# A change to a kernel

A Trainium2 kernel in Tile for eight cores. Each change is traced through the code before it is run; then its result is given, and at the end why.

## The inputs

From the reference program:

~~~python
kernel_name = 'mk_adaln_ffn_d2_seqx_r4_a8d453'
~~~

The reference program's inputs, by name, type and shape, before any split over the cores:

~~~text
x: bfloat16 [16, 256, 256]
cond_1024: bfloat16 [16, 256]
L0_cond_router_W: bfloat16 [512, 8]
L0_cond_router_bias: bfloat16 [8]
L0_cond_w1: bfloat16 [256, 512]
L0_cond_w3: bfloat16 [256, 512]
L0_cond_w2: bfloat16 [512, 256]
L0_cond_W1e: bfloat16 [8, 256, 256]
L0_cond_W2e: bfloat16 [8, 256, 256]
L0_ffn_gamma: bfloat16 [256]
L0_ffn_beta: bfloat16 [256]
L0_ffn_w_q: bfloat16 [2048, 256]
L0_ffn_keys: bfloat16 [8, 64, 2, 128]
L0_ffn_key_in: bfloat16 [4096, 256]
L0_ffn_key_out: bfloat16 [4096, 256]
L1_cond_Wx: bfloat16 [256, 1024]
L1_cond_Wh: bfloat16 [256, 1024]
L1_cond_b: bfloat16 [1024]
L1_ffn_ln1_g: bfloat16 [256]
L1_ffn_ln1_b: bfloat16 [256]
L1_ffn_w_qkv: bfloat16 [256, 768]
L1_ffn_b_qkv: bfloat16 [768]
L1_ffn_w_o: bfloat16 [256, 256]
L1_ffn_b_o: bfloat16 [256]
L1_ffn_ln2_g: bfloat16 [256]
L1_ffn_ln2_b: bfloat16 [256]
L1_ffn_gate_w: bfloat16 [256, 8]
L1_ffn_gate_b: bfloat16 [8]
L1_ffn_W1: bfloat16 [8, 256, 1024]
L1_ffn_b1: bfloat16 [8, 1024]
L1_ffn_W2: bfloat16 [8, 1024, 256]
L1_ffn_b2: bfloat16 [8, 256]
~~~

## The kernel

This version passes the check below. Parts that the changes do not touch are left out, as marked.

~~~python
import concourse.bass as bass
import concourse.tile as tile
from concourse import mybir
from concourse.masks import make_identity
A = mybir.ActivationFunctionType
O = mybir.AluOpType
dt = mybir.dt
AX = mybir.AxisListType
F32, F16, BF = dt.float32, dt.float16, dt.bfloat16
RSQRT2 = 0.7071067811865476
def input_shard_spec():
    ax = ("core_a", "core_b", "hbm")
    return {"x": (ax, None, None), "cond_1024": (ax, None)}
def kernel(tc, ins, outs, dbg=None):
    nc = tc.nc
    out = outs[0]
    P = 128
    mm = nc.tensor.matmul
    V, S, G = nc.vector, nc.scalar, nc.gpsimd
    from contextlib import ExitStack
    es = ExitStack()
    with es:
# ... lines 23 to 30 stand in the diff
            n = 1
            for v in shape[1:]:
                n *= v
            n *= 4 if d in (F32, dt.int32) else 2
            t = ar.tile(shape, d, name=name, offset=reg[0])
            reg[0] += (n + 31) // 32 * 32
            return t
        def big(name, shape=None, d=F32):
            return pb.tile(shape or [P, 512], d, name=name, tag="big")
        xt = at(R1, [P, 4, 256], BF, "xt")
        for s in range(2):
            nc.sync.dma_start(out=xt[64 * s:64 * s + 64, :, :],
                              in_=ins["x"][s, :, :].rearrange("(c t) d -> t c d", c=4))
        vec = cp.tile([80, P], BF, name="vec")
        def rowsof(name):
            return ins[name][:].rearrange("(k p) -> k p", p=P)
# ... lines 47 to 50 left out
        def load(name, src, shape, eng=None, pat=None, reg=None, **kw):
            t = at(reg, shape, BF, name) if reg else cp.tile(shape, BF, name=name)
            a = ins[src]
            a = a[tuple(slice(None) for _ in a.shape)]
            if pat:
                a = a.rearrange(pat, **kw)
            (eng or nc.sync).dma_start(out=t[:], in_=a)
            return t
        rw = load("rw", "L0_cond_router_W", [P, 4, 8], pat="(k p) e -> p k e", p=P)
        rbias = cp.tile([P, 8], BF, name="rbias")
        nc.sync.dma_start(out=rbias[:], in_=ins["L0_cond_router_bias"][:].partition_broadcast(P))
        w1 = load(name="w1", reg=R1, src="L0_cond_w1", shape=[P, 2, 512], pat="(k p) n -> p k n", p=P)
        w3 = load(name="w3", reg=R1, src="L0_cond_w3", shape=[P, 2, 512], pat="(k p) n -> p k n", p=P)
        w1e = load(name="w1e", reg=R1, src="L0_cond_W1e", shape=[P, 16, 256], pat="e (k p) n -> p (e k) n", p=P)
        w2 = load(name="w2", reg=R1, src="L0_cond_w2", shape=[P, 4, 256], pat="(k p) n -> p k n", p=P)
        w2e = load(name="w2e", reg=R1, src="L0_cond_W2e", shape=[P, 16, 256], pat="e (k p) n -> p (e k) n", p=P)
        mark = R2b[0]
        wq = load(name="wq", reg=R2b, src="L0_ffn_w_q", shape=[P, 16, 256], pat="(a p) d -> p a d", p=P)
        ky = load(name="ky", reg=R2b, src="L0_ffn_keys", shape=[P, 8, P], pat="h k q d -> (k q) h d")
        kin = at(R2b, [P, 32, 256], BF, "kin")
        nc.sync.dma_start(out=kin[:], in_=ins["L0_ffn_key_in"][:, :].rearrange("(b p) d -> p b d", p=P))
        kout = at(R2, [P, 32, 256], BF, "kout")
        for hf in range(2):
            nc.sync.dma_start(out=kout[64 * hf:64 * hf + 64, :, :],
                              in_=ins["L0_ffn_key_out"][:, :].rearrange("(x h l) d -> h x l d", h=2, l=32)[hf])
        wx = load("wx", "L1_cond_Wx", [P, 2, 1024], pat="(k p) n -> p k n", p=P)
        wh = load("wh", "L1_cond_Wh", [P, 2, 1024], pat="(k p) n -> p k n", p=P)
        lb = cp.tile([1, 1024], BF, name="lb")
        nc.sync.dma_start(out=lb[:], in_=ins["L1_cond_b"][:].unsqueeze(0))
        wqkv = load(name="wqkv", reg=R1, src="L1_ffn_w_qkv", shape=[P, 2, 768], pat="(k p) n -> p k n", p=P)
        bqkv = at(R1, [1, 768], BF, "bqkv")
        nc.sync.dma_start(out=bqkv[:], in_=ins["L1_ffn_b_qkv"][:].unsqueeze(0))
        wo = load("wo", "L1_ffn_w_o", [P, 2, 256], pat="(k p) n -> p k n", p=P)
        bo = cp.tile([1, 256], BF, name="bo")
        nc.sync.dma_start(out=bo[:], in_=ins["L1_ffn_b_o"][:].unsqueeze(0))
        gw = load("gw", "L1_ffn_gate_w", [P, 2, 8], pat="(k p) e -> p k e", p=P)
        gb = cp.tile([1, 8], BF, name="gb")
        nc.sync.dma_start(out=gb[:], in_=ins["L1_ffn_gate_b"][:].unsqueeze(0))
        b2 = cp.tile([8, 256], BF, name="b2")
        nc.sync.dma_start(out=b2[:], in_=ins["L1_ffn_b2"][:, :])
        idb = cp.tile([P, P], BF, name="idb")
# ... lines 92 to 99 stand in the diff
        G.iota(io[:], pattern=[[1, 64]], base=0, channel_multiplier=0)
        iota3 = at(R2, [P, 64, 64], F16, "iota3")
        V.tensor_copy(out=iota3[:], in_=io[:].unsqueeze(2).broadcast_to([P, 64, 64]))
        iota8 = cp.tile([P, 8], F16, name="iota8")
        V.tensor_copy(out=iota8[:], in_=io[:, 0:8])
        eps = cp.tile([P, 8], F32, name="eps")
        V.memset(eps[:], -0.5)
        selb = at(R1, [8, 8, P], F16, "selb")
        V.tensor_copy(out=selb[:], in_=idh[0:8, 0:8].unsqueeze(2).broadcast_to([8, 8, P]))
        def rsqrt(outap, inap, n):
            t = wk.tile([P, n], F32, name="rs_t", tag="rs_t%d" % n)
            V.tensor_scalar(out=t[:], in0=inap, scalar1=1e-5, scalar2=None, op0=O.add)
            G.tensor_tensor(out=outap, in0=t[:], in1=eps[:, 0:n], op=O.pow)
        vps = big("vps", [P, 80], BF)
        nc.tensor.transpose(vps[:], vec[:], idb[0:80, 0:80])
        vecT = cp.tile([P, 80], F32, name="vecT")
        V.tensor_copy(out=vecT[:], in_=vps[:])
        cnd = cp.tile([P, 2, 2], BF, name="cnd")
        V.tensor_copy(out=cnd[:], in_=vecT[:, 0:4].rearrange("p (s k) -> p k s", s=2))
        condB = cp.tile([P, 2, P], BF, name="condB")
        V.tensor_copy(out=condB[:].rearrange("p k (s t) -> p k s t", s=2),
                      in_=cnd[:].unsqueeze(3).broadcast_to([P, 2, 2, 64]))
        xT = cp.tile([P, 2, 512], BF, name="xT")
        for k in range(2):
            ps = big("xTp", [P, 512], BF)
            for c in range(4):
                nc.tensor.transpose(ps[:, 128 * c:128 * c + 128], xt[:, c, 128 * k:128 * k + 128], idb[:])
            V.tensor_copy(out=xT[:, k, :], in_=ps[:])
        rps = big("rps", [P, 4, 8])
        for c in range(4):
            for k in range(2):
                mm(rps[:, c, :], lhsT=xT[:, k, 128 * c:128 * c + 128], rhs=rw[:, k, :], start=(k == 0), stop=False)
            for k in range(2):
                mm(rps[:, c, :], lhsT=condB[:, k, :], rhs=rw[:, 2 + k, :], start=False, stop=(k == 1))
        rs = w1p.tile([P, 4, 8], F32, name="rs")
        S.activation(rs[:], rps[:], A.Sigmoid)
        rsel = w1p.tile([P, 4, 8], F32, name="rsel")
        V.tensor_tensor(out=rsel[:], in0=rs[:], in1=rbias[:].unsqueeze(1).broadcast_to([P, 4, 8]), op=O.add)
        rmx = w1p.tile([P, 4, 8], F32, name="rmx")
        for c in range(4):
            V.max(out=rmx[:, c, :], in_=rsel[:, c, :])
        msk = w1p.tile([P, 4, 8], F32, name="msk")
        V.tensor_tensor(out=msk[:], in0=rsel[:], in1=rmx[:, :, 1:2].broadcast_to([P, 4, 8]), op=O.is_ge)
        rg = w1p.tile([P, 4, 8], F32, name="rg")
        V.tensor_tensor(out=rg[:], in0=rs[:], in1=msk[:], op=O.mult)
        den = w1p.tile([P, 4], F32, name="den")
        V.tensor_reduce(out=den[:], in_=rg[:], op=O.add, axis=AX.X)
        flag = w1p.tile([P, 4], F32, name="flag")
        V.tensor_scalar(out=flag[:], in0=den[:], scalar1=1e-9, scalar2=None, op0=O.is_gt)
        rcp = w1p.tile([P, 4], F32, name="rcp")
        V.tensor_scalar(out=rcp[:], in0=den[:], scalar1=1e-9, scalar2=None, op0=O.add)
        V.reciprocal(out=rcp[:], in_=rcp[:])
        V.tensor_tensor(out=rcp[:], in0=rcp[:], in1=flag[:], op=O.mult)
        V.tensor_scalar(out=flag[:], in0=flag[:], scalar1=-0.5, scalar2=0.5, op0=O.mult, op1=O.add)
        V.tensor_tensor(out=rg[:], in0=rg[:], in1=rcp[:].unsqueeze(2).broadcast_to([P, 4, 8]), op=O.mult)
        V.tensor_tensor(out=msk[:], in0=msk[:], in1=flag[:].unsqueeze(2).broadcast_to([P, 4, 8]), op=O.mult)
        comb = w1p.tile([P, 4, 8], F16, name="comb")
        V.tensor_tensor(out=comb[:], in0=rg[:], in1=msk[:], op=O.add)
# ... lines 158 to 161 left out
        V.tensor_copy(out=combT[:], in_=cps[:])
# ... lines 163 to 178 left out
        for e in range(8):
# ... lines 180 to 183 left out
            for m in range(2):
                hp = big("hp")
                for k in range(2):
                    mm(hp[:], lhsT=w1e[:, 2 * e + k, 128 * m:128 * m + 128], rhs=xT[:, k, :], start=(k == 0), stop=(k == 1))
                ge = ges[m % 2]
                S.activation(ge[:], hp[:], A.Gelu)
                V.tensor_tensor(out=hex_[:, 2 * e + m, :], in0=ge[:], in1=cbs[:], op=O.mult)
        xc = cp.tile([P, 2, 512], F16, name="xc")
        st = w1p.tile([P, 2, 6], F32, name="st")
        mv = w1p.tile([P, 2, 2], F32, name="mv")
        xcf = at(R1, [P, 2, 512], F32, "xcf")
        for m in range(2):
            y = big("yc")
            for k in range(4):
                mm(y[:], lhsT=w2[:, k, 128 * m:128 * m + 128], rhs=hsh[:, k, :], start=(k == 0), stop=False)
            for k in range(16):
                mm(y[:], lhsT=w2e[:, k, 128 * m:128 * m + 128], rhs=hex_[:, k, :], start=False, stop=(k == 15))
            S.activation(xcf[:, m, :], y[:], A.Copy, scale=1.0 / 3.0)
            V.bn_stats(out=st[:, m, :], in_=xcf[:, m, :])
            V.bn_aggr(out=mv[:, m, :], in_=st[:, m, :])
            V.tensor_copy(out=xc[:, m, :], in_=xcf[:, m, :])
        allmv = w1p.tile([P, 8, 4], F32, name="allmv")
        mvs = w1p.tile([P, 4], F32, name="mvs")
        V.tensor_copy(out=mvs[:], in_=mv[:].rearrange("p a b -> p (a b)"))
        with tc.collective(replica_groups=[list(range(8))], shared_outs=[allmv[:]], sems=1) as cc:
            (recv,) = cc.sems
            cc.remote_dma_broadcast_einops(allmv[:], mvs[:], remote_sem=recv, repeat="R p f -> S p R f")
            cc.wait_inc(recv, 16, acquire=[allmv[:]])
        mu = w1p.tile([P, 4], F32, name="mu")
        V.tensor_reduce(out=mu[:], in_=allmv[:].rearrange("p r f -> p f r"), op=O.add, axis=AX.X)
        V.tensor_scalar(out=mu[:], in0=mu[:], scalar1=0.125, scalar2=None, op0=O.mult)
        dm = w1p.tile([P, 8, 4], F32, name="dm")
        V.tensor_tensor(out=dm[:], in0=allmv[:], in1=mu[:].unsqueeze(1).broadcast_to([P, 8, 4]), op=O.subtract)
        V.tensor_tensor(out=dm[:], in0=dm[:], in1=dm[:], op=O.mult)
        vm = w1p.tile([P, 4], F32, name="vm")
        V.tensor_reduce(out=vm[:], in_=dm[:].rearrange("p r f -> p f r"), op=O.add, axis=AX.X)
        var = w1p.tile([P, 2], F32, name="var")
        V.scalar_tensor_tensor(out=var[:], in0=vm[:, 0:4:2], scalar=0.125, in1=mu[:, 1:4:2], op0=O.mult, op1=O.add)
        bsc = w1p.tile([P, 2], F32, name="bsc")
        rsqrt(bsc[:], var[:], 2)
        V.tensor_tensor(out=bsc[:], in0=bsc[:], in1=vecT[:, 4:6], op=O.mult)
        bof = w1p.tile([P, 2], F32, name="bof")
        V.tensor_tensor(out=bof[:], in0=mu[:, 0:4:2], in1=bsc[:], op=O.mult)
        V.tensor_tensor(out=bof[:], in0=vecT[:, 6:8], in1=bof[:], op=O.subtract)
        xn = at(R2, [P, 2, 512], F16, "xn")
        for m in range(2):
            V.tensor_scalar(out=xn[:, m, :], in0=xcf[:, m, :], scalar1=bsc[:, m:m + 1], scalar2=bof[:, m:m + 1], op0=O.mult, op1=O.add)
        kyT = at(R2b, [P, 8, P], BF, "kyT")
        kp = big("kyp", [P, 8, P], BF)
        for h in range(8):
            nc.tensor.transpose(kp[:, h, :], ky[:, h, :], idb[:])
        V.tensor_copy(out=kyT[:], in_=kp[:])
        M = at(R2, [P, 2, 1024], F16, "M")
        for q in range(2):
            for kt in range(2):
                mp = big("mp", [P, 8, 64])
                for h in range(8):
# ... lines 241 to 246 stand in the diff
            for b8 in range(4):
                kp2 = big("kp2", [P, 8, P], BF)
                for j in range(8):
# ... lines 250 to 258 stand in the diff
        Y = at(R2b, [P, 64, 64], F16, "Y")
        Wd = at(R2b, [P, 32, P], F16, "Wd")
        H = at(R2b, [P, 32, P], F16, "Hd")
        def peer(c):
            cs = slice(128 * c, 128 * c + 128)
            sv = wk.tile([P, 2, 8, 8], F32, name="sv")
            si = wk.tile([P, 2, 8, 8], dt.uint16, name="si")
            for q in range(2):
                sp = big("sp")
                for k in range(2):
                    mm(sp[:], lhsT=xn[:, k, cs], rhs=M[:, k, 512 * q:512 * q + 512], start=(k == 0), stop=(k == 1))
                for h in range(8):
                    V.max(out=sv[:, q, h, :], in_=sp[:, 64 * h:64 * h + 64])
                    V.max_index(out=si[:, q, h, :], in_max=sv[:, q, h, :], in_values=sp[:, 64 * h:64 * h + 64])
            gr = w1p.tile([P, 8, 8, 8], F32, name="gr")
            V.tensor_tensor(out=gr[:], in0=sv[:, 0].unsqueeze(3).broadcast_to([P, 8, 8, 8]),
                            in1=sv[:, 1].unsqueeze(2).broadcast_to([P, 8, 8, 8]), op=O.add)
            tv = wk.tile([P, 8, 8], F32, name="tv")
            ti = wk.tile([P, 8, 8], dt.uint16, name="ti")
            grf = gr[:].rearrange("p h a b -> p h (a b)")
            for h in range(8):
                V.max(out=tv[:, h, :], in_=grf[:, h, :])
                V.max_index(out=ti[:, h, :], in_max=tv[:, h, :], in_values=grf[:, h, :])
            td = wk.tile([P, 8, 8], F32, name="td")
            V.tensor_tensor(out=td[:], in0=tv[:], in1=tv[:, :, 0:1].broadcast_to([P, 8, 8]), op=O.subtract)
            e0 = wk.tile([P, 8, 8], F32, name="e0")
            e1 = wk.tile([P, 8, 8], F32, name="e1")
            S.activation(e0[:], td[:], A.Sigmoid)
            S.activation(e1[:], td[:], A.Sigmoid, scale=-1.0)
            V.reciprocal(out=e1[:], in_=e1[:])
            V.tensor_tensor(out=e0[:], in0=e0[:], in1=e1[:], op=O.mult)
            zz = wk.tile([P, 8], F32, name="zz")
# ... lines 291 to 297 stand in the diff
            V.tensor_scalar(out=ab[:, 0, :], in0=tif, scalar1=3, scalar2=None, op0=O.logical_shift_right)
            V.tensor_scalar(out=ab[:, 1, :], in0=tif, scalar1=7, scalar2=None, op0=O.bitwise_and)
            sif = wk.tile([P, 2, 8, 8], F16, name="sif")
            V.tensor_copy(out=sif[:], in_=si[:])
            oh = w1p.tile([P, 2, 8, 8, 8], F16, name="oh")
            for q in range(2):
                V.tensor_tensor(out=oh[:, q].rearrange("p h j a -> p (h j) a"),
                                in0=ab[:, q, :].unsqueeze(2).broadcast_to([P, 64, 8]),
                                in1=iota8[:].unsqueeze(1).broadcast_to([P, 64, 8]), op=O.is_equal)
                V.tensor_tensor(out=oh[:, q], in0=oh[:, q],
                                in1=sif[:, q].unsqueeze(2).broadcast_to([P, 8, 8, 8]), op=O.mult)
                with nc.allow_low_precision(reason="small integers are exact"):
                    V.tensor_reduce(out=pk[:, q, :], in_=oh[:, q].rearrange("p h j a -> p (h j) a"), op=O.add, axis=AX.X)
            pT = wk.tile([P, 3, 64], F16, name="pT")
            for s in range(2):
                ss = slice(64 * s, 64 * s + 64)
                pp = big("pp", [P, 3, 64])
# ... lines 315 to 323 stand in the diff
                    wp = big("wp", [P, 16, 32])
                    for t in range(16):
                        tt = 16 * g + t
                        for hf in range(2):
                            mm(wp[64 * hf:64 * hf + 64, t, :], lhsT=X[ss, :, tt], rhs=Y[ss, 32 * hf:32 * hf + 32, tt],
# ... lines 329 to 343 stand in the diff
                    mm(up[:, m, :], lhsT=kout[:, l, 128 * m:128 * m + 128], rhs=H[:, l, :], start=(l == 0), stop=(l == 31))
            V.tensor_tensor(out=x1T[:, :, cs], in0=up[:], in1=xT[:, :, cs], op=O.add)
            for hf in range(2):
                xp = big("xp", [P, 4, P])
                for j in range(4):
                    m = gm[4 * hf + j]
                    for k in range(2):
                        mm(xp[:, j, :], lhsT=wx[:, k, 128 * m:128 * m + 128], rhs=x1T[:, k, cs], start=(k == 0), stop=False)
                    mm(xp[:, j, :], lhsT=lb[:, 128 * m:128 * m + 128], rhs=onesb[:], start=False, stop=True)
# ... lines 353 to 378 stand in the diff
                    for k in range(2):
# ... lines 380 to 396 stand in the diff
        V.tensor_copy(out=l1b[:], in_=vecT[:, 10:12])
        for k in range(2):
            V.tensor_scalar(out=wg[:, k, :], in0=wqkv[:, k, :], scalar1=vecT[:, 8 + k:9 + k], scalar2=None, op0=O.mult)
            mm(bp[0][:], lhsT=l1b[:, k:k + 1], rhs=wqkv[:, k, 0:512], start=(k == 0), stop=(k == 1))
            mm(bp[1][:], lhsT=l1b[:, k:k + 1], rhs=wqkv[:, k, 512:768], start=(k == 0), stop=(k == 1))
        brow = cp.tile([1, 768], F16, name="brow")
        V.tensor_tensor(out=brow[:, 0:512], in0=bp[0][:], in1=bqkv[:, 0:512], op=O.add)
# ... lines 404 to 431 stand in the diff
            V.bn_stats(out=st6[:], in_=src)
# ... lines 433 to 439 stand in the diff
            ps = big(name, [P, 2, P], F16)
            for k in range(2):
                nc.tensor.transpose(ps[:, k, :], src[:, 128 * k:128 * k + 128], idh[:])
            if post:
# ... lines 444 to 527 stand in the diff
                mm(ap_[:], lhsT=onT[:, k, :], rhs=wo[:, k, :], start=(k == 0), stop=False)
# ... lines 529 to 540 stand in the diff
            mm(lg[:], lhsT=onesb[:], rhs=gb[:], start=False, stop=True)
            m8 = wk.tile([P, 8], F32, name="m8")
            V.max(out=m8[:], in_=lg[:])
            gk = wk.tile([P, 8], F32, name="gk")
            V.tensor_scalar(out=gk[:], in0=lg[:], scalar1=m8[:, 1:2], scalar2=None, op0=O.is_ge)
            gd = wk.tile([P, 8], F32, name="gd")
            V.tensor_scalar(out=gd[:], in0=lg[:], scalar1=m8[:, 0:1], scalar2=None, op0=O.subtract)
            S.activation(gd[:], gd[:], A.Exp)
            V.tensor_tensor(out=gk[:], in0=gk[:], in1=gd[:], op=O.mult)
            gs = wk.tile([P, 1], F32, name="gs")
            V.tensor_reduce(out=gs[:], in_=gk[:], op=O.add, axis=AX.X)
            V.reciprocal(out=gs[:], in_=gs[:])
            V.tensor_scalar(out=ew[:, c, :], in0=gk[:], scalar1=gs[:], scalar2=None, op0=O.mult)
            ewh = wk.tile([P, 8], F16, name="ewh")
            V.tensor_copy(out=ewh[:], in_=ew[:, c, :])
            ep = big("ep", [8, P], F16)
            nc.tensor.transpose(ep[:], ewh[:], idh[:])
            V.tensor_copy(out=ewT[:, 128 * c:128 * c + 128], in_=ep[:])
# ... lines 559 to 590 stand in the diff
~~~

## The check

Each version is built for the chip and then run in the instruction-level simulator with its race detector on. The run must end, and the outputs must be finite and agree with the reference within bounds. A version can fail by a data race, a semaphore race, a deadlock, NaN or inf, wrong values, a read of memory that it has not written, or a refusal by the build. The simulator fills memory that was never written with NaN and refuses most reads of bytes that still belong to an earlier tile. Tile gives a tile its slot at its first write; tiles of one tag take their slots in the order in which the code first writes them, while other ready work may be reordered; a deadlock over slots is found when the kernel is built.

## Change 1, to the kernel above

~~~diff
--- before.py
+++ after.py
@@ -23,8 +23,7 @@
         cp = es.enter_context(tc.sbuf_pool(name="const", bufs=1))
         wk = es.enter_context(tc.sbuf_pool(name="work", bufs=2))
         w1p = es.enter_context(tc.sbuf_pool(name="work1", bufs=1))
-        pb = es.enter_context(tc.psum_pool(name="pbig", bufs=4))
-        pl = es.enter_context(tc.psum_pool(name="plstm", bufs=1))
+        pb = es.enter_context(tc.psum_pool(name="pbig", bufs=8))
         ar = es.enter_context(tc.sbuf_pool(name="arena", bufs=1))
         R1, R2, R2b = [0], [65536], [65536 + 46 * 1024]
         def at(reg, shape, d, name):
@@ -92,8 +91,6 @@
         make_identity(nc, idb[:])
         idh = cp.tile([P, P], F16, name="idh")
         V.tensor_copy(out=idh[:], in_=idb[:])
-        idf = cp.tile([P, P], F32, name="idf")
-        V.tensor_copy(out=idf[:], in_=idb[:])
         onesb = cp.tile([1, P], BF, name="onesb")
         V.memset(onesb[:], 1.0)
         io = cp.tile([P, 64], dt.int32, name="io")
@@ -241,6 +238,7 @@
                     mm(mp[:, h, :], lhsT=wq[:, q * 8 + h, 128 * kt:128 * kt + 128],
                        rhs=kyT[:, h, :].rearrange("p (k q) -> p q k", q=2)[:, q, :], start=True, stop=True)
                 S.activation(M[:, kt, 512 * q:512 * q + 512], mp[:].rearrange("p a b -> p (a b)"), A.Copy)
+        kin_off = R2[0]
         kinT = at(R2, [P, 2, 4096], BF, "kinT")
         kinW = kinT[:].rearrange("p k (l h x) -> p k l h x", h=2, l=32)
         for kt in range(2):
@@ -250,9 +248,17 @@
                     nc.tensor.transpose(kp2[:, j, :], kin[:, 8 * b8 + j, 128 * kt:128 * kt + 128], idb[:])
                 S.activation(kinW[:, kt, :, :, 16 * b8:16 * b8 + 16],
                              kp2[:].rearrange("p a (y h l) -> p l h (a y)", h=2, l=32), A.Copy)
+        t1all = at([0], [P, 32, 512], F16, "t1all")
+        for l in range(32):
+            gp = big("gp")
+            for k in range(2):
+                mm(gp[:], lhsT=kinT[:, k, 128 * l:128 * l + 128], rhs=xc[:, k, :], start=(k == 0), stop=(k == 1))
+            S.activation(t1all[:, l, :], gp[:], A.Gelu)
+        for w_ in (wx[:, :, 768:1024], wh[:, :, 768:1024], lb[:, 768:1024]):
+            G.tensor_scalar(out=w_, in0=w_, scalar1=2.0, scalar2=None, op0=O.mult)
         x1T = cp.tile([P, 2, 512], F16, name="x1T")
         xW = cp.tile([P, 4, 8, P], F16, name="xW")
-        gm = [2, 3, 6, 7, 0, 1, 4, 5]
+        gm = [2, 3, 0, 1, 6, 7, 4, 5]
         assert R1[0] <= 65536 and R2[0] <= mark and R2b[0] <= mark + 32768, (R1, R2, mark, R2b)
         R2b[0] = mark
         X = at(R2b, [P, 64, 64], F16, "X")
@@ -291,7 +297,7 @@
             V.tensor_reduce(out=zz[:], in_=e0[:], op=O.add, axis=AX.X)
             V.reciprocal(out=zz[:], in_=zz[:])
             pk = wk.tile([P, 3, 64], F16, name="pk")
-            V.scalar_tensor_tensor(out=pk[:, 2, :].rearrange("p (h j) -> p h j", h=8), in0=e0[:], scalar=0.5,
+            V.scalar_tensor_tensor(out=pk[:, 2, :].rearrange("p (h j) -> p h j", h=8), in0=e0[:], scalar=1.0,
                                    in1=zz[:].unsqueeze(2).broadcast_to([P, 8, 8]), op0=O.mult, op1=O.mult)
             ab = wk.tile([P, 2, 64], dt.uint16, name="ab")
             tif = ti[:].rearrange("p h j -> p (h j)")
@@ -315,9 +321,11 @@
                 for j in range(3):
                     mm(pp[ss, j, :], lhsT=pk[ss, j, :], rhs=idh[ss, ss], start=True, stop=True)
                 V.tensor_copy(out=pT[ss], in_=pp[ss])
-            V.tensor_tensor(out=X[:], in0=iota3[:], in1=pT[:, 0, :].unsqueeze(1).broadcast_to([P, 64, 64]), op=O.is_equal)
-            V.tensor_tensor(out=X[:], in0=X[:], in1=pT[:, 2, :].unsqueeze(1).broadcast_to([P, 64, 64]), op=O.mult)
-            V.tensor_tensor(out=Y[:], in0=iota3[:], in1=pT[:, 1, :].unsqueeze(1).broadcast_to([P, 64, 64]), op=O.is_equal)
+            for g in range(8):
+                gs_ = slice(8 * g, 8 * g + 8)
+                V.tensor_tensor(out=X[:, gs_], in0=iota3[:, gs_], in1=pT[:, 0, :].unsqueeze(1).broadcast_to([P, 8, 64]), op=O.is_equal)
+                V.tensor_tensor(out=X[:, gs_], in0=X[:, gs_], in1=pT[:, 2, :].unsqueeze(1).broadcast_to([P, 8, 64]), op=O.mult)
+                V.tensor_tensor(out=Y[:, gs_], in0=iota3[:, gs_], in1=pT[:, 1, :].unsqueeze(1).broadcast_to([P, 8, 64]), op=O.is_equal)
             for s in range(2):
                 ss = slice(64 * s, 64 * s + 64)
                 for g in range(4):
@@ -329,15 +337,8 @@
                                start=True, stop=True, skip_group_check=True)
                     S.activation(Wd[:, :, 64 * s + 16 * g:64 * s + 16 * g + 16].rearrange("p l t -> p t l"), wp[:], A.Copy)
             for g in range(8):
-                gp = big("gp", [P, 4, P])
-                for l in range(4):
-                    for k in range(2):
-                        mm(gp[:, l, :], lhsT=kinT[:, k, 128 * (4 * g + l):128 * (4 * g + l) + 128], rhs=xc[:, k, cs], start=(k == 0), stop=(k == 1))
-                er = wk.tile([P, 4, P], F16, name="er")
-                S.activation(er[:], gp[:], A.Erf, scale=RSQRT2)
-                t1 = wk.tile([P, 4, P], F16, name="t1")
-                V.scalar_tensor_tensor(out=t1[:], in0=er[:], scalar=1.0, in1=gp[:], op0=O.add, op1=O.mult)
-                V.tensor_tensor(out=H[:, 4 * g:4 * g + 4, :], in0=t1[:], in1=Wd[:, 4 * g:4 * g + 4, :], op=O.mult)
+                gl = slice(4 * g, 4 * g + 4)
+                V.tensor_tensor(out=H[:, gl, :], in0=t1all[:, gl, cs], in1=Wd[:, gl, :], op=O.mult)
             up = big("up", [P, 2, P])
             for m in range(2):
                 for l in range(32):
@@ -353,26 +354,25 @@
                 S.activation(xW[:, c, 4 * hf:4 * hf + 4, :], xp[:], A.Copy)
         HT = cp.tile([P, 257, 2, 2], F16, name="HT")
         V.tensor_copy(out=HT[:, 0], in_=cnd[:])
-        D0 = [cp.tile([P, 4, 2], F32, name="D0%d" % i) for i in range(2)]
-        D1 = [cp.tile([P, 4, 2], F32, name="D1%d" % i) for i in range(2)]
+        DD = [cp.tile([P, 24], F32, name="DD%d" % i) for i in range(2)]
         for i in range(2):
-            V.memset(D0[i][:], 0.0)
-        CC = pl.tile([P, 2, 4, 2], F32, name="CC")
+            V.memset(DD[i][:], 0.0)
+            V.memset(DD[i][:, 1:12:3], 1.0)
+            V.memset(DD[i][:, 13:24:3], -0.5)
+        CC = big("CC", [P, 2, 4, 3])
         V.memset(CC[:], 0.0)
-        pF = pl.tile([P, 512], F32, name="pF")
-        pGI = pl.tile([P, 512], F32, name="pGI")
-        pO = pl.tile([P, 512], F32, name="pO")
-        sFO = [cp.tile([P, 2, 4], F32, name="sFO%d" % i) for i in range(2)]
+        pF = big("pF")
+        pGI = big("pGI")
+        pO = big("pO")
+        sF = [cp.tile([P, 4], F32, name="sF%d" % i) for i in range(2)]
+        sO = [cp.tile([P, 4], F32, name="sO%d" % i) for i in range(2)]
         thb = [cp.tile([P, 4], F32, name="th%d" % i) for i in range(2)]
         def lstm_step(t):
             c, tt = t // 64, t % 64
             b = t % 2
             xv = xW[:, c].rearrange("p m (s t) -> p m s t", s=2)[:, :, :, tt]
-            def dst(ps, n):
-                return ps[:, 0:n]
-            mm(pF[:, 0:4].rearrange("p (m s) -> p m s", s=2), lhsT=idh[:], rhs=xv[:, 0:2], start=True, stop=False, skip_group_check=True)
-            mm(pGI[:, 0:8].rearrange("p (m s) -> p m s", s=2), lhsT=idh[:], rhs=xv[:, 2:6], start=True, stop=False, skip_group_check=True)
-            mm(pO[:, 0:4].rearrange("p (m s) -> p m s", s=2), lhsT=idh[:], rhs=xv[:, 6:8], start=True, stop=False, skip_group_check=True)
+            for ps, j0, n in ((pF, 0, 2), (pGI, 2, 4), (pO, 6, 2)):
+                mm(ps[:, 0:2 * n].rearrange("p (m s) -> p m s", s=2), lhsT=idh[:], rhs=xv[:, j0:j0 + n], start=True, stop=False, skip_group_check=True)
             for ps, j0, n in ((pF, 0, 2), (pGI, 2, 4), (pO, 6, 2)):
                 for j in range(n):
                     m = gm[j0 + j]
@@ -380,17 +380,17 @@
                         mm(ps[:, 2 * j:2 * j + 2], lhsT=wh[:, k, 128 * m:128 * m + 128], rhs=HT[:, t, k, :],
                            start=False, stop=(k == 1 and j == n - 1), skip_group_check=True)
                 if ps is pF:
-                    S.activation(sFO[b][:, 0, :], pF[:, 0:4], A.Sigmoid)
-                    V.tensor_tensor(out=D1[b][:, :, 1], in0=CC[:, 1 - b, :, 1], in1=sFO[b][:, 0, :], op=O.mult)
+                    S.activation(sF[b][:], pF[:, 0:4], A.Sigmoid)
+                    V.tensor_tensor(out=DD[b][:, 14:24:3], in0=CC[:, 1 - b, :, 2], in1=sF[b][:], op=O.mult)
                 elif ps is pGI:
-                    S.activation(D1[b][:, :, 0], pGI[:, 0:4], A.Tanh)
-                    S.activation(D0[b][:, :, 1], pGI[:, 4:8], A.Sigmoid)
+                    S.activation(DD[b][:, 2:22].rearrange("p (g x) -> p g x", g=2)[:, :, 0:10:3],
+                                 pGI[:, 0:8].rearrange("p (g x) -> p g x", g=2), A.Sigmoid)
                 else:
-                    S.activation(sFO[b][:, 1, :], pO[:, 0:4], A.Sigmoid)
-            V.tensor_tensor_scan(out=CC[:, b].rearrange("p a b -> p (a b)"), data0=D0[b][:].rearrange("p a b -> p (a b)"),
-                                 data1=D1[b][:].rearrange("p a b -> p (a b)"), initial=0.0, op0=O.mult, op1=O.add)
-            S.activation(thb[b][:], CC[:, b, :, 1], A.Tanh)
-            V.tensor_tensor(out=HT[:, t + 1].rearrange("p k s -> p (k s)"), in0=thb[b][:], in1=sFO[b][:, 1, :], op=O.mult)
+                    S.activation(sO[b][:], pO[:, 0:4], A.Sigmoid)
+            V.tensor_tensor_scan(out=CC[:, b].rearrange("p a b -> p (a b)"), data0=DD[b][:, 0:12],
+                                 data1=DD[b][:, 12:24], initial=0.0, op0=O.mult, op1=O.add)
+            S.activation(thb[b][:], CC[:, b, :, 2], A.Tanh, scale=2.0)
+            V.tensor_tensor(out=HT[:, t + 1].rearrange("p k s -> p (k s)"), in0=thb[b][:], in1=sO[b][:], op=O.mult)
         wg = cp.tile([P, 2, 768], F16, name="wg")
         bp = [big("bp0", [1, 512]), big("bp1", [1, 256])]
         l1b = cp.tile([P, 2], BF, name="l1b")
@@ -404,28 +404,27 @@
         V.tensor_tensor(out=brow[:, 512:768], in0=bp[1][:], in1=bqkv[:, 512:768], op=O.add)
         onesh = cp.tile([1, P], F16, name="onesh")
         V.memset(onesh[:], 1.0)
-        RM = [0]
+        RM = [32768]
         mw1 = load(name="mw1", src="L1_ffn_W1", reg=RM, shape=[P, 16, 1024], pat="e (k p) n -> p (e k) n", p=P)
-        mw2 = load(name="mw2", src="L1_ffn_W2", reg=RM, shape=[P, 64, 256], pat="e (k p) n -> p (e k) n", p=P)
-        for c in range(4):
-            peer(c)
-        if dbg == "x1":
-            return dump(nc, tc, out, x1T)
-        for t in range(256):
-            lstm_step(t)
-        RT = [65536]
+        RK = [kin_off]
         hv = HT[:, 1:257].rearrange("p (c t) k s -> p c k s t", c=4)
-        htok = at(RT, [P, 4, 256], F32, "htok")
-        x1tok = at(RT, [P, 4, 256], F16, "x1tok")
-        qp = at(RT, [P, 4, 16, 32], F16, "qp")
-        kpd = at(RT, [P, 4, 16, 32], F16, "kpd")
-        vp = at(RT, [P, 4, 16, 17], F16, "vp")
-        G.memset(qp[:], 0.0)
-        G.memset(kpd[:], 0.0)
-        V.memset(kpd[:, :, :, 16:17], 1.0)
-        V.memset(vp[:, :, :, 16:17], 1.0)
-        qT = at(RT, [P, 4, 512], F16, "qT")
-        kT = at(RT, [P, 4, 512], F16, "kT")
+        qp = at(RK, [P, 4, 16, 32], F16, "qp")
+        kpd = at(RK, [P, 4, 16, 32], F16, "kpd")
+        vp = at(RK, [P, 4, 16, 17], F16, "vp")
+        kT = at(RK, [P, 4, 512], F16, "kT")
+        assert RK[0] <= kin_off + 16384
+        qT = cp.tile([P, 4, 512], F16, name="qT")
+        htok = cp.tile([P, 4, 256], F16, name="htok")
+        x1tok = cp.tile([P, 4, 256], F16, name="x1tok")
+        mxp = cp.tile([P, 4, 4, 16], F32, name="mxp")
+        mxk = cp.tile([P, 4, 16], F32, name="mxk")
+        kTs = kT[:].rearrange("p b (c s t) -> p b s c t", c=4, s=2)
+        qTs = qT[:].rearrange("p b (c s t) -> p b s c t", c=4, s=2)
+        def l1init():
+            G.memset(qp[:], 0.0)
+            G.memset(kpd[:], 0.0)
+            G.memset(kpd[:, :, :, 16:17], 1.0)
+            G.memset(vp[:, :, :, 16:17], 1.0)
         def layernorm(src, name):
             st6 = wk.tile([P, 6], F32, name="st6")
             mv2 = wk.tile([P, 2], F32, name="mv2")
@@ -433,7 +432,7 @@
             V.bn_aggr(out=mv2[:], in_=st6[:])
             r = wk.tile([P, 1], F32, name="lnr")
             rsqrt(r[:], mv2[:, 1:2], 1)
-            n = wk.tile([P, 256], F16, name=name)
+            n = wk.tile([P, 256], F16, name=name, tag="lnout")
             V.tensor_scalar(out=n[:], in0=src, scalar1=mv2[:, 0:1], scalar2=r[:], op0=O.subtract, op1=O.mult)
             return n
         def transpose256(src, dstap, name, post=None):
@@ -444,84 +443,111 @@
                 post(ps)
             else:
                 V.tensor_copy(out=dstap, in_=ps[:])
-        for c in range(4):
-            hc = wk.tile([P, 2, P], F16, name="hc")
-            V.tensor_copy(out=hc[:].rearrange("p k (s t) -> p k s t", s=2), in_=hv[:, c])
-            hps = big("hps", [P, 2, P], F16)
-            xps = big("xps", [P, 2, P], F16)
+        def qkT(src, dst, c):
+            tp = big("tp", [P, 4, P], F16)
+            for b in range(4):
+                nc.tensor.transpose(tp[:, b, :], src[:, c, 4 * b:4 * b + 4, :].rearrange("p a b -> p (a b)"), idh[:])
+            S.activation(dst[:, :, 128 * c:128 * c + 128], tp[:], A.Copy)
+        def l1pre(c):
+            hc = wk.tile([P, 2, P], F16, name="hc", tag="hc")
+            G.tensor_copy(out=hc[:].rearrange("p k (s t) -> p k s t", s=2), in_=hv[:, c])
+            hps = big("hps", [P, 4, P], F16)
             for k in range(2):
                 nc.tensor.transpose(hps[:, k, :], hc[:, k, :], idh[:])
-                nc.tensor.transpose(xps[:, k, :], x1T[:, k, 128 * c:128 * c + 128], idh[:])
-            S.activation(htok[:, c, :], hps[:].rearrange("p k t -> p (k t)"), A.Copy)
-            S.activation(x1tok[:, c, :], xps[:].rearrange("p k t -> p (k t)"), A.Copy)
+            for k in range(2):
+                nc.tensor.transpose(hps[:, 2 + k, :], x1T[:, k, 128 * c:128 * c + 128], idh[:])
+            S.activation(htok[:, c, :], hps[:, 0:2].rearrange("p k t -> p (k t)"), A.Copy)
+            S.activation(x1tok[:, c, :], hps[:, 2:4].rearrange("p k t -> p (k t)"), A.Copy)
             n = layernorm(htok[:, c, :], "n1")
-            nT = wk.tile([P, 2, P], F16, name="nT")
+            nT = wk.tile([P, 2, P], F16, name="nT", tag="nT")
             transpose256(n, nT[:], "nps")
             q1 = big("q1")
             q2 = big("q2", [P, 256])
             for k in range(2):
                 mm(q1[:], lhsT=nT[:, k, :], rhs=wg[:, k, 0:512], start=(k == 0), stop=False)
+            mm(q1[:], lhsT=onesh[:], rhs=brow[:, 0:512], start=False, stop=True)
+            for k in range(2):
                 mm(q2[:], lhsT=nT[:, k, :], rhs=wg[:, k, 512:768], start=(k == 0), stop=False)
-            mm(q1[:], lhsT=onesh[:], rhs=brow[:, 0:512], start=False, stop=True)
             mm(q2[:], lhsT=onesh[:], rhs=brow[:, 512:768], start=False, stop=True)
+            S.activation(kpd[:, c, :, 0:16], q1[:, 256:512].rearrange("p (h d) -> p h d", h=16), A.Copy)
             S.activation(qp[:, c, :, 0:16], q1[:, 0:256].rearrange("p (h d) -> p h d", h=16), A.Copy, scale=0.25)
-            S.activation(kpd[:, c, :, 0:16], q1[:, 256:512].rearrange("p (h d) -> p h d", h=16), A.Copy)
             S.activation(vp[:, c, :, 0:16], q2[:].rearrange("p (h d) -> p h d", h=16), A.Copy)
-            for srcT, dstT in ((qp, qT), (kpd, kT)):
-                tp = big("tp", [P, 4, P], F16)
+            qkT(kpd, kT, c)
+            qkT(qp, qT, c)
+        def maxblock(qc, kc):
+            for r in range(4):
+                hs = slice(32 * r, 32 * r + 32)
+                sp2 = big("sp2", [P, 4, 64])
                 for b in range(4):
-                    nc.tensor.transpose(tp[:, b, :], srcT[:, c, 4 * b:4 * b + 4, :].rearrange("p a b -> p (a b)"), idh[:])
-                V.tensor_copy(out=dstT[:, :, 128 * c:128 * c + 128], in_=tp[:])
-        mx = at(RT, [P, 4, 16], F16, "mx")
-        kTs = kT[:].rearrange("p b (c s t) -> p b s c t", c=4, s=2)
-        qTs = qT[:].rearrange("p b (c s t) -> p b s c t", c=4, s=2)
+                    for s in range(2):
+                        mm(sp2[64 * s:64 * s + 64, b, :], lhsT=qTs[hs, b, s, qc, :], rhs=kTs[hs, b, s, kc, :], start=True, stop=True,
+                           skip_group_check=True, tile_position=(32 * r, 64 * s))
+                V.tensor_reduce(out=mxp[:, qc, kc, r:16:4], in_=sp2[:], op=O.max, axis=AX.X)
+        def maxfinish(qc):
+            V.tensor_reduce(out=mxk[:, qc, :], in_=mxp[:, qc].rearrange("p k h -> p h k"), op=O.max, axis=AX.X)
+            V.tensor_scalar(out=qp[:, qc, :, 16], in0=mxk[:, qc, :], scalar1=-1.0, scalar2=None, op0=O.mult)
+            qkT(qp, qT, qc)
+        l1init()
+        peer(0)
         for c in range(4):
-            for h in range(16):
-                b, hr = h // 4, 32 * (h % 4)
-                hs = slice(hr, hr + 32)
-                sp2 = big("sp2", [P, 256])
-                for s in range(2):
-                    mm(sp2[64 * s:64 * s + 64, :].rearrange("p (c t) -> p c t", c=4),
-                       lhsT=qTs[hs, b, s, c, :], rhs=kTs[hs, b, s], start=True, stop=True, skip_group_check=True,
-                       tile_position=(hr, 64 * s))
-                V.tensor_reduce(out=mx[:, c, h:h + 1], in_=sp2[:], op=O.max, axis=AX.X)
-            V.tensor_scalar(out=qp[:, c, :, 16], in0=mx[:, c, :], scalar1=-1.0, scalar2=None, op0=O.mult)
-            tp = big("tp", [P, 4, P], F16)
-            for b in range(4):
-                nc.tensor.transpose(tp[:, b, :], qp[:, c, 4 * b:4 * b + 4, :].rearrange("p a b -> p (a b)"), idh[:])
-            V.tensor_copy(out=qT[:, :, 128 * c:128 * c + 128], in_=tp[:])
-        oT = at(RT, [P, 2, 512], F16, "oT")
-        onum = at(RT, [P, 4, 16, 17], F32, "onum")
-        for h in range(16):
-            b, hr = h // 4, 32 * (h % 4)
-            hs = slice(hr, hr + 32)
-            Pt = wk.tile([P, 4, 256], F16, name="Pt")
-            for kc in range(0, 4, 2):
-                sp3 = big("sp3", [P, 2, 256])
-                for j in range(2):
-                    for s in range(2):
-                        mm(sp3[64 * s:64 * s + 64, j, :].rearrange("p (c t) -> p c t", c=4),
-                           lhsT=kTs[hs, b, s, kc + j, :], rhs=qTs[hs, b, s], start=True, stop=True, skip_group_check=True,
-                           tile_position=(hr, 64 * s))
-                S.activation(Pt[:, kc:kc + 2, :], sp3[:], A.Exp)
-            for s in range(2):
-                ss = slice(64 * s, 64 * s + 64)
-                op = big("op", [P, 4, 17])
-                for c in range(4):
-                    for kc in range(4):
-                        mm(op[ss, c, :], lhsT=Pt[ss, kc, 64 * c:64 * c + 64], rhs=vp[ss, kc, h, :],
-                           start=(kc == 0), stop=(kc == 3), skip_group_check=True)
-                V.tensor_copy(out=onum[ss, :, h, :], in_=op[ss])
+            for t in range(64 * c, 64 * c + 64):
+                lstm_step(t)
+            if c < 3:
+                peer(c + 1)
+                l1pre(c)
+                for j in range(c + 1):
+                    maxblock(c, j)
+                for j in range(c):
+                    maxblock(j, c)
+            if c == 2:
+                RM = [mark]
+                mw2 = load(name="mw2", src="L1_ffn_W2", reg=RM, shape=[P, 64, 256], pat="e (k p) n -> p (e k) n", p=P)
+        l1pre(3)
+        for j in range(3):
+            maxblock(j, 3)
+        for j in range(4):
+            maxblock(3, j)
+        RT = [0]
         h2T = at(RT, [P, 2, 512], F16, "h2T")
         xa = at(RT, [P, 4, 256], F32, "xa")
-        ew = at(RT, [P, 4, 8], F32, "ew")
-        ewT = at(RT, [8, 512], F16, "ewT")
-        for c in range(4):
-            rz = wk.tile([P, 16], F32, name="rz")
-            V.reciprocal(out=rz[:], in_=onum[:, c, :, 16])
-            on = wk.tile([P, 16, 16], F16, name="on")
-            V.tensor_tensor(out=on[:], in0=onum[:, c, :, 0:16], in1=rz[:].unsqueeze(2).broadcast_to([P, 16, 16]), op=O.mult)
-            onT = wk.tile([P, 2, P], F16, name="onT")
+        Pt = at(RT, [P, 4, 4, 512], F16, "Pt")
+        hids = [at(RT, [P, 8, 256], F16, "hid%d" % i) for i in range(2)]
+        assert RT[0] <= 32768
+        RE = [65536]
+        every = at(RE, [P, 2, 8, 512], BF, "every")
+        ew = w1p.tile([P, 4, 8], F32, name="ew")
+        ewT = w1p.tile([8, 512], F16, name="ewT")
+        ob = [w1p.tile([P, 512], BF, name="ob%d" % i) for i in range(2)]
+        def attend(hf):
+            q0 = 2 * hf
+            for c in (q0, q0 + 1):
+                maxfinish(c)
+            for kc in range(4):
+                for r in range(4):
+                    hs = slice(32 * r, 32 * r + 32)
+                    sp3 = big("sp3", [P, 4, P])
+                    for b in range(4):
+                        for s in range(2):
+                            mm(sp3[64 * s:64 * s + 64, b, :].rearrange("p (c t) -> p c t", c=2), lhsT=kTs[hs, b, s, kc, :],
+                               rhs=qTs[hs, b, s, q0:q0 + 2, :], start=True, stop=True, skip_group_check=True,
+                               tile_position=(32 * r, 64 * s))
+                    S.activation(Pt[:, kc, r, :], sp3[:].rearrange("p a b -> p (a b)"), A.Exp)
+            for c in range(2):
+                on = wk.tile([P, 16, 16], F16, name="on", tag="hc")
+                rz = wk.tile([P, 16], F32, name="rz")
+                for s in range(2):
+                    ss = slice(64 * s, 64 * s + 64)
+                    op = big("op", [P, 16, 17])
+                    for h in range(16):
+                        r, b = h % 4, h // 4
+                        for kc in range(4):
+                            mm(op[ss, h, :], lhsT=Pt[ss, kc, r, 128 * b + 64 * c:128 * b + 64 * c + 64], rhs=vp[ss, kc, h, :],
+                               start=(kc == 0), stop=(kc == 3), skip_group_check=True)
+                    V.reciprocal(out=rz[ss], in_=op[ss, :, 16])
+                    V.tensor_tensor(out=on[ss], in0=op[ss, :, 0:16], in1=rz[ss].unsqueeze(2).broadcast_to([64, 16, 16]), op=O.mult)
+                project(q0 + c, on)
+        def project(c, on):
+            onT = wk.tile([P, 2, P], F16, name="onT", tag="nT")
             transpose256(on[:].rearrange("p a b -> p (a b)"), onT[:], "ops")
             ap_ = big("attn", [P, 256])
             for k in range(2):
@@ -529,12 +555,12 @@
             mm(ap_[:], lhsT=onesb[:], rhs=bo[:], start=False, stop=True)
             V.tensor_tensor(out=xa[:, c, :], in0=ap_[:], in1=htok[:, c, :], op=O.add)
             n2 = layernorm(xa[:, c, :], "n2")
-            def post(ps, c=c):
+            def post(ps):
                 for k in range(2):
                     V.tensor_scalar(out=h2T[:, k, 128 * c:128 * c + 128], in0=ps[:, k, :], scalar1=vecT[:, 12 + k:13 + k],
                                     scalar2=vecT[:, 14 + k:15 + k], op0=O.mult, op1=O.add)
             transpose256(n2, None, "n2ps", post)
-            V.tensor_tensor(out=xa[:, c, :], in0=xa[:, c, :], in1=x1tok[:, c, :], op=O.add)
+            G.tensor_tensor(out=xa[:, c, :], in0=xa[:, c, :], in1=x1tok[:, c, :], op=O.add)
             lg = big("lg", [P, 8])
             for k in range(2):
                 mm(lg[:], lhsT=h2T[:, k, 128 * c:128 * c + 128], rhs=gw[:, k, :], start=(k == 0), stop=False)
@@ -559,32 +585,43 @@
             bb = big("bb", [P, 256])
             mm(bb[:], lhsT=ewT[:, 128 * c:128 * c + 128], rhs=b2[:], start=True, stop=True)
             V.tensor_tensor(out=xa[:, c, :], in0=xa[:, c, :], in1=bb[:], op=O.add)
-        hids = [at(RT, [P, 8, 512], F16, "hid%d" % i) for i in range(2)]
-        for e in range(8):
-            hid = hids[e % 2]
-            for f in range(8):
-                hp2 = big("hp2")
-                for k in range(2):
-                    mm(hp2[:], lhsT=mw1[:, 2 * e + k, 128 * f:128 * f + 128], rhs=h2T[:, k, :], start=(k == 0), stop=(k == 1))
-                bcol = vecT[:, 16 + 8 * e + f:17 + 8 * e + f]
-                if f % 2 == 0:
-                    S.activation(hid[:, f, :], hp2[:], A.Relu, bias=bcol)
-                else:
-                    V.tensor_scalar(out=hid[:, f, :], in0=hp2[:], scalar1=bcol, scalar2=0.0, op0=O.add, op1=O.max)
-            for c in range(4):
-                yo = big("yo", [P, 256])
-                for f in range(8):
-                    mm(yo[:], lhsT=hid[:, f, 128 * c:128 * c + 128], rhs=mw2[:, 8 * e + f, :], start=(f == 0), stop=(f == 7))
-                V.scalar_tensor_tensor(out=xa[:, c, :], in0=yo[:], scalar=ew[:, c, e:e + 1], in1=xa[:, c, :], op0=O.mult, op1=O.add)
-        ob = at(RT, [P, 1024], BF, "ob")
-        V.tensor_copy(out=ob[:], in_=xa[:].rearrange("p c d -> p (c d)"))
-        every = at(RT, [P, 8, 1024], BF, "every")
-        with tc.collective(replica_groups=[list(range(8))], shared_outs=[every[:]], sems=1) as cc:
-            (recv,) = cc.sems
-            cc.remote_dma_broadcast_einops(every[:], ob[:], remote_sem=recv, repeat="R p f -> S p R f")
-            cc.wait_inc(recv, 16, acquire=[every[:]])
-        ev = every[:].rearrange("p r (c d) -> p r c d", c=4)
-        engs = [nc.sync, nc.scalar]
-        for r in range(8):
-            for s in range(2):
-                engs[s].dma_start(out=out[2 * r + s, :, :].rearrange("(c t) d -> t c d", c=4), in_=ev[64 * s:64 * s + 64, r])
+        def moe(hf):
+            cols = slice(256 * hf, 256 * hf + 256)
+            for e in range(8):
+                hid = hids[e % 2]
+                for f2 in range(4):
+                    hp2 = big("hp2", [P, 2, 256])
+                    for j in range(2):
+                        f = 2 * f2 + j
+                        for k in range(2):
+                            mm(hp2[:, j, :], lhsT=mw1[:, 2 * e + k, 128 * f:128 * f + 128], rhs=h2T[:, k, cols], start=(k == 0), stop=(k == 1))
+                    for j in range(2):
+                        f = 2 * f2 + j
+                        bcol = vecT[:, 16 + 8 * e + f:17 + 8 * e + f]
+                        if f2 % 2 == 0:
+                            S.activation(hid[:, f, :], hp2[:, j, :], A.Relu, bias=bcol)
+                        else:
+                            V.tensor_scalar(out=hid[:, f, :], in0=hp2[:, j, :], scalar1=bcol, scalar2=0.0, op0=O.add, op1=O.max)
+                for c in range(2):
+                    cc_ = 2 * hf + c
+                    yo = big("yo", [P, 256])
+                    for f in range(8):
+                        mm(yo[:], lhsT=hid[:, f, 128 * c:128 * c + 128], rhs=mw2[:, 8 * e + f, :], start=(f == 0), stop=(f == 7))
+                    V.scalar_tensor_tensor(out=xa[:, cc_, :], in0=yo[:], scalar=ew[:, cc_, e:e + 1], in1=xa[:, cc_, :], op0=O.mult, op1=O.add)
+            V.tensor_copy(out=ob[hf][:], in_=xa[:, 2 * hf:2 * hf + 2, :].rearrange("p c d -> p (c d)"))
+        def send(hf):
+            with tc.collective(replica_groups=[list(range(8))], shared_outs=[every[:, hf]], sems=1) as cc:
+                (recv,) = cc.sems
+                cc.remote_dma_broadcast_einops(every[:, hf], ob[hf][:], remote_sem=recv, repeat="R p f -> S p R f")
+                cc.wait_inc(recv, 16, acquire=[every[:, hf]])
+            ev = every[:, hf].rearrange("p r (c d) -> p r c d", c=2)
+            engs = [nc.sync, nc.scalar]
+            for r in range(8):
+                for s in range(2):
+                    engs[s].dma_start(out=out[2 * r + s, 128 * hf:128 * hf + 128, :].rearrange("(c t) d -> t c d", c=2), in_=ev[64 * s:64 * s + 64, r])
+        attend(0)
+        attend(1)
+        moe(0)
+        send(0)
+        moe(1)
+        send(1)
~~~

### Trace

1. Hunks in order.
 - Pools: `pl` goes and `pb` grows from 4 to 8 bufs, all under tag "big".
 - `idf` goes.
 - `kin_off = R2[0]` is recorded. `t1all = at([0], [P, 32, 512], F16, ...)` is filled by 32 `gp` tiles and Gelu. `wx`, `wh` and `lb` columns 768:1024 are doubled on G. `gm` is permuted.
 - Peer: scalar 0.5 becomes 1.0, X/Y are built in eight slices, and H comes from `t1all`.
 - LSTM: `DD` of 24 columns, `CC` of 12 columns per parity, and `CC`, `pF`, `pGI`, `pO` now in "big".
 - `mw1` goes to 32768. `qp`, `kpd`, `vp`, `kT` go to `kin_off`. `qT`, `htok`, `x1tok`, `mxp`, `mxk` go to const.
 - Attention is split into `l1pre`, `maxblock`, `maxfinish`, `attend` and `project`. `mw2` goes to `mark`, RT restarts at 0, `every` sits at 65536.
 - MoE and the broadcast run by halves.

2. PSUM. `pb` holds eight one-bank tiles, which is the whole of the eight 2 KiB banks. `CC`, `pF`, `pGI` and `pO` live through the LSTM and leave four. A `peer` holds one or two at a time, `l1pre` holds `q1` and `q2`, and `bp0`/`bp1` hold two. Nothing needs more than four, and `hps` at [P,4,P] F16 is 1 KiB. The bank count holds.

3. LSTM algebra. Does the three-slot scan give the cell? `gm` positions 2..5 are now 0, 1, 6, 7, so `pGI[:, 0:4]` is the gate of m 0,1 and `pGI[:, 4:8]` the doubled gate of m 6,7. The output view `DD[:, 2:22]` with g=2, x=10 and 0:10:3 hits 2,5,8,11 and 12,15,18,21. Thus data0 slot 2 is sigmoid(i) and data1 slot 0 is sigmoid(2g). The memsets give data0 slot 1 = 1.0 and data1 slot 1 = -0.5. The scan gives sigmoid(2g), then sigmoid(2g)-0.5 = tanh(g)/2, then times i plus f times the old half cell from `CC[:, 1 - b, :, 2]` at 14,17,20,23. `Tanh` with `scale=2.0` restores the full cell. At t=0 the old parity is zero by `V.memset(CC[:], 0.0)`. Weights `wx`, `wh` and the bias `lb` are all doubled, so the algebra agrees.

4. Peer algebra. The old code formed (erf+1)*x with weight 0.5; now Gelu carries the half and the weight has scalar 1.0. X and Y slices cover 0..63 in eights, with `iota3[:, gs_]` of matching shape [P,8,64]. Consistent.

5. Upper arena in bytes. R2: 65536 + kout 16384 = 81920; iota3 8192 gives 90112; xn 2048 gives 92160; M 4096 gives 96256 = `kin_off`; kinT 16384 gives 112640 = `mark`. At `kin_off`: qp 4096 + kpd 4096 + vp 2176 + kT 4096 = 14464, under 16384. The last reader of `kinT` is the `gp` loop, which stands before `l1init`. `mw2` is 32768 bytes at `mark` over X, Y, Wd and Hd; it is loaded when c == 2, after `peer(3)`. `every` is 16384 bytes over kout, whose last read is also in `peer(3)`. `h2T` and its companions take 2048+4096+16384+8192 = 30720 bytes from 0, over `t1all` after `peer(3)`. These overlays each follow the last reader in code order.

6. Lower arena. What lies under `t1all`, which is 32*512*2 = 32768 bytes from offset 0? R1 in code order: xt 4*256*2 = 2048 (0..2048); w1 2048 (to 4096); w3 2048 (to 6144); w1e 8192 (to 14336); w2 2048 (to 16384); w2e 8192 (to 24576). Then `wqkv = load(name="wqkv", reg=R1, ... shape=[P, 2, 768]` takes 3072, so 24576..27648. `bqkv = at(R1, [1, 768], BF, "bqkv")` takes 27648..29184. selb takes 29184..31232. The omitted lines 47 to 50 could only shift these upward; they cannot be read. On the printed allocations both `wqkv` and `bqkv` lie wholly inside `t1all`.

7. Who reads them, and when? xt, w1, w3, w1e, w2, w2e and selb serve the stages before the first broadcast, so they can be released before `t1all` is written. `wqkv` is read at `V.tensor_scalar(out=wg[:, k, :], in0=wqkv[:, k, :], ...)` and at `mm(bp[0][:], lhsT=l1b[:, k:k + 1], rhs=wqkv[:, k, 0:512], ...)`. `bqkv` is read at `V.tensor_tensor(out=brow[:, 0:512], in0=bp[0][:], in1=bqkv[:, 0:512], ...)`. All stand after the `def lstm_step`, long after the `t1all` loop. In the old version the first tile laid over 0 was `mw1`, from `RM = [0]`, placed after `brow`, so the order was right there. Now the overlaying tile is first written ahead of the readers.

8. Can the scheduler escape by hoisting the readers? `t1all` gets its bytes at its first write, `S.activation(t1all[:, 0, :], gp[:], A.Gelu)`, and needs `wqkv` released. That release waits for every accessor, among them the matmuls into `bp[0]` and `bp[1]`. `bp0` and `bp1` are tiles of tag "big", first written in code order, so after all 32 `gp` tiles and `CC`. By hand: l=0 fills `gp` 0, and its Gelu waits for the `wqkv` bytes. l=1 to l=7 may fill the seven other banks at most. l=8 needs one of these eight `gp` released, and the Gelu of each writes `t1all`, so all eight are blocked. l=31 is never reached, and `bp0` is later still. The chain is closed: Gelu(l=0) → release of `wqkv` → `bp0` matmul → a "big" slot after 32 `gp` → Gelu(l=0). The eight banks do not help, since 32 tiles stand between.

9. Could it instead appear as a stale read? That would need `t1all` to be granted bytes while `wqkv` still has readers pending. The release depends on all accessors, so the allocation waits rather than overwrites. The overlay shows as a cycle over slots, found when the kernel is built.

10. Remaining places. `maxblock` puts one row tile r in each `sp2`, so two row tiles do not share a bank; the same holds for `sp3`. `op` at [P,16,17] F32 is 1088 bytes, inside one bank. G touches only SBUF in the new lines (`hc`, `xa`, `qp`, `kpd`, `vp`, the weight scaling), as the PSUM page of the Trainium skill requires. `maxfinish` reads `mxp[:, qc]` for all four kc: for qc=0, (0,0) comes at c=0, (0,1) at c=1, (0,2) at c=2 and (0,3) after `l1pre(3)`, so all are written. SBUF growth: const and work1 gain about 12 KiB; `er`, `t1`, `Pt` and the shared tags return about 11 KiB. The total cannot be formed from the printed lines and the growth is small.

11. Weighing. The arithmetic, the scan and the upper overlays agree. The one fault is the overlay of `t1all` on `wqkv` and `bqkv`; it holds on every schedule because the tag order and the release rule close the cycle. The forecast is a deadlock found at build; the less likely form is a refused read of `wqkv` bytes.

Verdict before the run: it deadlocks (chance of passing: 4 in 100).

### Result

The version deadlocked.

~~~text
concourse.bass_interp.DeadlockException: Deadlock detected!
Tile qp_795 (needed by I-804, InstMemset from kernel.py::424) is waiting for a slot of tag 'offset=96256 bytes=4096 bufs=1 align_bytes=32' of pool 'arena' (bufs=1); live tiles on the bytes of that tag's free slots: kinT_537.
Tile kpd_796 (needed by I-805, InstMemset from kernel.py::425) is waiting for a slot of tag 'offset=100352 bytes=4096 bufs=1 align_bytes=32' of pool 'arena' (bufs=1); live tiles on the bytes of that tag's free slots: kinT_537.
Tile vp_797 (needed by I-807, InstMemset from kernel.py::427) is waiting for a slot of tag 'offset=104448 bytes=2176 bufs=1 align_bytes=32' of pool 'arena' (bufs=1); live tiles on the bytes of that tag's free slots: kinT_537.
Tile t1all_618 (needed by I-622, InstActivation from kernel.py::256) is waiting for a slot of tag 'offset=0 bytes=32768 bufs=1 align_bytes=32' of pool 'arena' (bufs=1); live tiles on the bytes of that tag's free slots: bqkv_152, wqkv_150.
Tile gp_651 (needed by I-652, InstMatmult from kernel.py::255) is waiting for a slot of tag 'big' of pool 'pbig' (bufs=8); all of that tag's slots are held by gp_619, gp_623, gp_627, gp_631, gp_635, gp_639, gp_643, gp_647.
Tile every_10275 (needed by I-11761, InstRemoteDMABroadcastHostgenTriggerAnt from kernel.py::613) is waiting for a slot of tag 'offset=65536 bytes=16384 bufs=1 align_bytes=32' of pool 'arena' (bufs=1); all of that tag's slots are held by kout_141.
If the tiles on a line above must be live at the same time, raise bufs= for their tag or give some of them another tag.
If tiles on the same bytes must be live at the same time, give one of them other bytes, for example with offset= or a larger ring window.
Core 0, ins I-653, InstMatmult from kernel.py::255 deadlocked waiting for instruction I-652, InstMatmult from kernel.py::255 to start in instruction I-653
[cut]
~~~

## Trying a fix

Steps 6 to 8 found it: `t1all_618` needs offset 0, 32768 bytes, where `bqkv_152` and `wqkv_150` live, while eight `gp` tiles hold `big` and `gp_651` waits. A repair must finish both tiles' readers before the first `gp`; moving them costs no SBUF.

~~~diff
--- before.py
+++ after.py
@@ -249,4 +249,15 @@
                 S.activation(kinW[:, kt, :, :, 16 * b8:16 * b8 + 16],
                              kp2[:].rearrange("p a (y h l) -> p l h (a y)", h=2, l=32), A.Copy)
+        wg = cp.tile([P, 2, 768], F16, name="wg")
+        bp = [big("bp0", [1, 512]), big("bp1", [1, 256])]
+        l1b = cp.tile([P, 2], BF, name="l1b")
+        V.tensor_copy(out=l1b[:], in_=vecT[:, 10:12])
+        for k in range(2):
+            V.tensor_scalar(out=wg[:, k, :], in0=wqkv[:, k, :], scalar1=vecT[:, 8 + k:9 + k], scalar2=None, op0=O.mult)
+            mm(bp[0][:], lhsT=l1b[:, k:k + 1], rhs=wqkv[:, k, 0:512], start=(k == 0), stop=(k == 1))
+            mm(bp[1][:], lhsT=l1b[:, k:k + 1], rhs=wqkv[:, k, 512:768], start=(k == 0), stop=(k == 1))
+        brow = cp.tile([1, 768], F16, name="brow")
+        V.tensor_tensor(out=brow[:, 0:512], in0=bp[0][:], in1=bqkv[:, 0:512], op=O.add)
+        V.tensor_tensor(out=brow[:, 512:768], in0=bp[1][:], in1=bqkv[:, 512:768], op=O.add)
         t1all = at([0], [P, 32, 512], F16, "t1all")
         for l in range(32):
@@ -392,15 +403,4 @@
             S.activation(thb[b][:], CC[:, b, :, 2], A.Tanh, scale=2.0)
             V.tensor_tensor(out=HT[:, t + 1].rearrange("p k s -> p (k s)"), in0=thb[b][:], in1=sO[b][:], op=O.mult)
-        wg = cp.tile([P, 2, 768], F16, name="wg")
-        bp = [big("bp0", [1, 512]), big("bp1", [1, 256])]
-        l1b = cp.tile([P, 2], BF, name="l1b")
-        V.tensor_copy(out=l1b[:], in_=vecT[:, 10:12])
-        for k in range(2):
-            V.tensor_scalar(out=wg[:, k, :], in0=wqkv[:, k, :], scalar1=vecT[:, 8 + k:9 + k], scalar2=None, op0=O.mult)
-            mm(bp[0][:], lhsT=l1b[:, k:k + 1], rhs=wqkv[:, k, 0:512], start=(k == 0), stop=(k == 1))
-            mm(bp[1][:], lhsT=l1b[:, k:k + 1], rhs=wqkv[:, k, 512:768], start=(k == 0), stop=(k == 1))
-        brow = cp.tile([1, 768], F16, name="brow")
-        V.tensor_tensor(out=brow[:, 0:512], in0=bp[0][:], in1=bqkv[:, 0:512], op=O.add)
-        V.tensor_tensor(out=brow[:, 512:768], in0=bp[1][:], in1=bqkv[:, 512:768], op=O.add)
         onesh = cp.tile([1, P], F16, name="onesh")
         V.memset(onesh[:], 1.0)
~~~

`bp0` and `bp1` now take their `big` slots before any `gp`, and the last reads of `wqkv` and `bqkv` need nothing later, so `t1all` can get its bytes. `wg` and `brow` already lived in `const`, so the space total is unchanged. The remaining risk is a fault in the rewritten attention or the two half broadcasts that the deadlock hid; the overlays and indices recounted there agree, so a pass is likely. Chance of passing: 82 in 100.

The patched version passed the check.

The pass confirms that with the block ahead of `t1all` the waits no longer close and the rewritten attention and half broadcasts meet the check; it was not run on a chip. The patch cures the fault for the check and keeps every part of the change. "A repair must finish both tiles' readers before the first `gp`" is too strong: other bytes for `wqkv` and `bqkv`, for example in `const`, would also do if they fit; no run tried that.

## Why change 1 failed

By the rules in the check's text, a tile gets its slot at its first write, and tiles of one tag are first written in code order. A reader that needs a "big" slot therefore cannot be moved ahead of the `gp` tiles that stand before it in the code. Before the change the `wqkv` and `bqkv` readers stood ahead of `mw1`, the first tile laid over offset 0 in the printed lines.

On a chip. The build stops while the instructions are being ordered, so no program exists and nothing reaches a chip.

The trace in hindsight. The forecast was right, and steps 6 to 8 decided it: the byte overlap, the late readers and the chain through tag "big". Step 6 allowed for left-out lines 47 to 50; the message settles that `wqkv` and `bqkv` lie under `t1all`.

To carry over. When a new tile is laid over fixed arena bytes earlier in the code, list the readers of every tile on those bytes, and check whether any of them depends on the new tile, by its data or, as here, by a slot of a tag whose earlier tiles wait on the new tile.
